# A change to a kernel

A Trainium2 kernel in Tile for eight cores. Each change is traced through the code before it is run; then its result is given, and at the end why.

## The inputs

From the reference program:

~~~python
kernel_name = 'mk_seq_postln_d1_jaxref_r2_3c4de4'
_drawn_inputs = setup_float32
def setup_float32(seed: int=0):
    np.random.seed(seed)
    _w = jnp.asarray
    def _L0_attn_setup():
        import jax, jax.numpy as jnp
        import numpy as np
        B, S, D_IN, D_H = (8, 1024, 512, 512)
        LR = 0.01
        key = jax.random.key(0)
        ks = jax.random.split(key, 6)
        return {'in_seq': jax.random.normal(ks[0], (B, S, D_IN), jnp.float32), 'theta_K': jax.random.normal(ks[1], (D_H, D_IN), jnp.float32) * 0.02, 'theta_V': jax.random.normal(ks[2], (D_H, D_IN), jnp.float32) * 0.02, 'theta_Q': jax.random.normal(ks[3], (D_H, D_IN), jnp.float32) * 0.02, 'W0': jax.random.normal(ks[4], (D_H, D_H), jnp.float32) * 0.02, 'b0': jnp.zeros((D_H,), jnp.float32)}
    _L0_attn_in = _L0_attn_setup()
    def _L0_ffn_setup():
        import jax, jax.numpy as jnp
        import numpy as np
        E = 8
        K = 2
        key = jax.random.key(0)
        ks = jax.random.split(key, 8)
        B, T, d = (4, 1024, 512)
        h = 4 * d // E
        s = 0.02
        X = jax.random.normal(ks[0], (B, T, d), jnp.float32)
        routing_W = jax.random.normal(ks[1], (E, d), jnp.float32) * s
        expert_bias = jnp.zeros((E,), jnp.float32)
        sW1 = jax.random.normal(ks[2], (d, h), jnp.float32) * s
        sb1 = jnp.zeros((h,), jnp.float32)
        sW2 = jax.random.normal(ks[3], (h, d), jnp.float32) * s
        sb2 = jnp.zeros((d,), jnp.float32)
        rW1 = jax.random.normal(ks[4], (E, d, h), jnp.float32) * s
        rb1 = jnp.zeros((E, h), jnp.float32)
        rW2 = jax.random.normal(ks[5], (E, h, d), jnp.float32) * s
        rb2 = jnp.zeros((E, d), jnp.float32)
        return dict(X=X, routing_W=routing_W, expert_bias=expert_bias, sW1=sW1, sb1=sb1, sW2=sW2, sb2=sb2, rW1=rW1, rb1=rb1, rW2=rW2, rb2=rb2)
    _L0_ffn_in = _L0_ffn_setup()
    _d = {'L0_attn_in_seq': _L0_attn_in['in_seq'], 'L0_attn_theta_K': _L0_attn_in['theta_K'], 'L0_attn_theta_V': _L0_attn_in['theta_V'], 'L0_attn_theta_Q': _L0_attn_in['theta_Q'], 'L0_attn_W0': _L0_attn_in['W0'], 'L0_attn_b0': _L0_attn_in['b0'], 'L0_ffn_routing_W': _L0_ffn_in['routing_W'], 'L0_ffn_expert_bias': _L0_ffn_in['expert_bias'], 'L0_ffn_sW1': _L0_ffn_in['sW1'], 'L0_ffn_sb1': _L0_ffn_in['sb1'], 'L0_ffn_sW2': _L0_ffn_in['sW2'], 'L0_ffn_sb2': _L0_ffn_in['sb2'], 'L0_ffn_rW1': _L0_ffn_in['rW1'], 'L0_ffn_rb1': _L0_ffn_in['rb1'], 'L0_ffn_rW2': _L0_ffn_in['rW2'], 'L0_ffn_rb2': _L0_ffn_in['rb2']}
    _x0 = _d['L0_attn_in_seq']
    _d['L0_attn_in_seq'] = jax.random.normal(jax.random.fold_in(jax.random.key(0), 1), (2, 4096, 512), dtype=_x0.dtype)
    del _x0
    return _d
def setup_float32(seed=0):
    import zlib
    import numpy as np
    out = dict(_drawn_inputs(seed))
    spreads = {'L0_attn_b0': (0.0, 0.1),
     'L0_ffn_expert_bias': (0.0, 0.1),
     'L0_ffn_sb1': (0.0, 0.506),
     'L0_ffn_sb2': (0.0, 0.1),
     'L0_ffn_rb1': (0.0, 0.324),
     'L0_ffn_rb2': (0.0, 0.1)}
    factors = {'L0_attn_theta_K': 3.154, 'L0_attn_theta_V': 3.217}
    for name, (base, spread) in spreads.items():
        noise = np.random.default_rng([zlib.crc32(name.encode()), seed]).standard_normal(out[name].shape)
        drawn = base * np.exp(spread * noise) if base else spread * noise
        out[name] = jnp.asarray(drawn.astype(out[name].dtype))
    for name, factor in factors.items():
        out[name] = (out[name] * factor).astype(out[name].dtype)
    return out
def setup_inputs():
    return {k: jnp.asarray(v).astype(jnp.bfloat16) for k, v in setup_float32(0).items()}
~~~

## The kernel

This version passes the check below. Lines that stand in the diff are not repeated here, as marked.

~~~python
import concourse.bass as bass
import concourse.tile as tile
from concourse import mybir
from concourse.libnrt import PhysicalAddress, get_dma_mask_from_physical, logical_to_physical_core_id
BF = mybir.dt.bfloat16
F32 = mybir.dt.float32
U32 = mybir.dt.uint32
ALU = mybir.AluOpType
ACT = mybir.ActivationFunctionType
P = 128
NB = 8
T = NB * P
D = 512
KC = 4
H = 256
E = 8
BETA = 0.01 * 2.0 / D
EPS = 1e-5
GROUPS = [list(range(8))]
SF = KC * 513 + 8
AF = 2 * KC * P + P
def input_shard_spec():
    seg = ("core_b", "hbm")
    return {
        "L0_attn_in_seq": ("core_a", seg, None),
        "L0_attn_theta_V": (seg, None),
        "L0_attn_W0": (seg, None),
        "L0_attn_b0": (seg,),
    }
NARM = 512
def _target(arm, rank):
    lg = arm.logical - arm.logical % 8 + rank
    ph = logical_to_physical_core_id(lg, arm.node_id_4, trn_type="TRN2")
    return ph, PhysicalAddress.from_phys(ph, node_id=arm.node_id_4)
def _engines(arm, ph):
    return [e for e in range(16) if get_dma_mask_from_physical(arm.pa.phys, ph) >> e & 1]
def _mask(engines):
    return sum(1 << e for e in engines)
def kernel(tc, ins, outs):
    nc = tc.nc
# ... lines 41 to 53 stand in the diff
                nc.scalar.activation(dst, src, ACT.Copy, scale=scale, bias=bias or 0.0)
        else:
            if scale is None:
                nc.vector.tensor_copy(dst, src)
            elif bias is None:
# ... lines 59 to 71 stand in the diff
        W1 = const.tile([P, 9, KC, H], BF, name="W1")
        W2 = const.tile([P, 9, 2, D], BF, name="W2")
        b1 = const.tile([P, 18], F32, name="b1")
        b2 = const.tile([16, D], BF, name="b2")
        rWT = const.tile([P, KC, E], BF, name="rWT")
        eb = const.tile([1, E], BF, name="eb")
        ident = const.tile([P, P], BF, name="ident")
        ones = const.tile([P, P], BF, name="ones")
        sAll = const.tile([P, 4, SF], BF, name="sAll")
        rcv = const.tile([P, 4, AF], BF, name="rcv")
        cc = es.enter_context(tc.collective(
            replica_groups=GROUPS, sems=2 + NPIECE,
            shared_outs=[sAll[:], rcv[:]] + [r[:, :, :, :] for r in res_out]))
        def to_group(dst_of, src_of, sem):
            for arm in tc.SwitchCoreId([mybir.EngineType.Pool], n=NARM):
                rank = arm.logical % 8
                for c in range(4):
                    ph, pa = _target(arm, rank - rank % 4 + c)
                    cc.remote_dma(dst_of(rank % 4), src_of(c), remote_sem=sem, pid=pa.pnc, routing_id=pa.rid,
                                  dma_engine_mask=_mask(_engines(arm, ph)))
        wk = es.enter_context(tc.tile_pool(name="wk", bufs=2))
        at = tc.tile_pool(name="attn", bufs=1)
        ap_ = at.__enter__()
        thK = ap_.tile([P, KC, D], BF, name="thK")
        thQ = ap_.tile([P, KC, D], BF, name="thQ")
        thV = ap_.tile([P, D], BF, name="thV")
        W0 = ap_.tile([P, D], BF, name="W0")
        b0 = ap_.tile([1, P], BF, name="b0")
        nhalf = const.tile([P, 1], F32, name="nhalf")
        nc.gpsimd.memset(nhalf[:], -0.5)
        xv = x_in[0].rearrange("(n p) d -> p n d", p=P)
        def ld_x(eng, i):
            eng.dma_start(out=xh[:, i, 0:D], in_=xv[:, i, :])
        ld_x(nc.sync, 0)
        nc.scalar.dma_start(out=thK[:], in_=ins["L0_attn_theta_K"][:, :].rearrange("(c p) d -> p c d", p=P))
        for i in range(1, NB):
            ld_x(nc.sync, i)
        nc.scalar.dma_start(out=W0[:], in_=ins["L0_attn_W0"][:, :])
        nc.scalar.dma_start(out=thV[:], in_=ins["L0_attn_theta_V"][:, :])
        nc.scalar.dma_start(out=b0[:], in_=ins["L0_attn_b0"][None, :])
        nc.sync.dma_start(out=thQ[:], in_=ins["L0_attn_theta_Q"][:, :].rearrange("(c p) d -> p c d", p=P))
        nc.sync.dma_start(out=W1[:, 0:8], in_=ins["L0_ffn_rW1"][:, :, :].rearrange("e (c p) h -> p e c h", p=P))
        nc.sync.dma_start(out=W1[:, 8], in_=ins["L0_ffn_sW1"][:, :].rearrange("(c p) h -> p c h", p=P))
        nc.sync.dma_start(out=W2[:, 0:8], in_=ins["L0_ffn_rW2"][:, :, :].rearrange("e (c p) d -> p e c d", p=P))
        nc.sync.dma_start(out=W2[:, 8], in_=ins["L0_ffn_sW2"][:, :].rearrange("(c p) d -> p c d", p=P))
        nc.sync.dma_start(out=b2[0:8, :], in_=ins["L0_ffn_rb2"][:, :])
        nc.sync.dma_start(out=b2[8:9, :], in_=ins["L0_ffn_sb2"][None, :])
        nc.sync.dma_start(out=eb[:], in_=ins["L0_ffn_expert_bias"][None, :])
        nc.gpsimd.memset(ones[:], 1.0)
# ... lines 121 to 131 stand in the diff
        def transpose_to(dst, srcs):
# ... lines 133 to 147 stand in the diff
            for m in range(KC):
                a = pst()
                for k in range(KC):
# ... lines 151 to 206 stand in the diff
            TT2 = inv.tile([P, NB, P], BF, name="TT2", tag="TT")
            for h in range(2):
                js = range(4 * h, 4 * h + 4)
# ... lines 210 to 247 stand in the diff
            for (c0, c1) in halves:
# ... lines 249 to 255 stand in the diff
                mm(a[:, c:c + 1], lhsT=Kh[:, i, c * P:(c + 1) * P], rhs=Zx[:, i, D:D + 1], start=(i == 0), stop=(i == NB - 1))
        for i in range(NB):
            mm(a[:, 4:5], lhsT=ones[:], rhs=Zx[:, i, D:D + 1], start=(i == 0), stop=(i == NB - 1))
# ... lines 259 to 329 stand in the diff
            nc.vector.bn_stats(stt[:], y)
            nc.vector.bn_aggr(mv[:, 0:2], stt[:])
            nc.vector.tensor_scalar(mv[:, 1:2], mv[:, 1:2], EPS, None, op0=ALU.add)
            nc.gpsimd.tensor_tensor(mv[:, 2:3], mv[:, 1:2], nhalf[:, 0:1], op=ALU.pow)
# ... lines 334 to 341 stand in the diff
            tb = slice(i * P, (i + 1) * P)
# ... lines 343 to 352 stand in the diff
        for i in range(NB):
            attn_out(i)
            if i >= 2:
                attn_T(i - 2)
        b1r = wk.tile([18, P], BF, name="b1r", bufs=1)
        nc.sync.dma_start(out=b1r[0:16, :], in_=ins["L0_ffn_rb1"][:, :].rearrange("e (c p) -> (e c) p", p=P))
        nc.sync.dma_start(out=b1r[16:18, :], in_=ins["L0_ffn_sb1"][:].rearrange("(c p) -> c p", p=P))
        rWr = wk.tile([E, D], BF, name="rWr", bufs=1)
        nc.sync.dma_start(out=rWr[:], in_=ins["L0_ffn_routing_W"][:, :])
        t = pst((P, 18), BF)
        nc.tensor.transpose(t[:], b1r[:], ident[0:18, 0:18])
        nc.vector.tensor_copy(b1[:], t[:])
        t = pst((P, KC, E), BF)
        for k in range(KC):
            nc.tensor.transpose(t[:, k, :], rWr[:, k * P:(k + 1) * P], ident[0:E, 0:E])
        nc.vector.tensor_copy(rWT[:], t[:])
        inv_p.__exit__(None, None, None)
        at.__exit__(None, None, None)
        fp = es.enter_context(tc.tile_pool(name="ffn", bufs=1))
        gate = fp.tile([P, NB, E], F32, name="gate")
        mask = fp.tile([P, NB, E], F32, name="mask")
        cmb = fp.tile([P, NB, 16], BF, name="cmb")
        cT = fp.tile([16, T], BF, name="cT")
        cbc = fp.tile([P, E, T], BF, name="cbc")
        res = fp.tile([P, NB, D], BF, name="res")
        iota8 = fp.tile([P, E], F32, name="iota8")
        nc.gpsimd.iota(iota8[:], pattern=[[1, E]], base=0, channel_multiplier=0, allow_small_or_imprecise_dtypes=True)
        nc.gpsimd.memset(cmb[:], 0.0)
        nc.gpsimd.memset(cmb[:, :, 8:9], 1.0)
        hs = [fp.tile([P, 18, 512], BF, name="hs%d" % n) for n in range(2)]
        def gate_h(n, e, m):
            q = 2 * e + m
            nc.vector.tensor_tensor(hs[n][:, q, :], hs[n][:, q, :], cbc[:, e, n * 512:(n + 1) * 512], op=ALU.mult)
        def ffn1(n, e, gated=True):
            for m in range(2):
                a = pst()
                for k in range(KC):
                    mm(a[:], lhsT=W1[:, e, k, m * P:(m + 1) * P], rhs=x2T[:, k, n * 512:(n + 1) * 512],
                       start=(k == 0), stop=(k == KC - 1))
                q = 2 * e + m
                nc.scalar.activation(hs[n][:, q, :], a[:], ACT.Silu, bias=b1[:, q:q + 1])
                if e < 8 and gated:
                    gate_h(n, e, m)
        def routing(blocks):
            i0, i1 = blocks[0], blocks[-1] + 1
            a = pst((P, len(blocks), E))
            for i in blocks:
                tb = slice(i * P, (i + 1) * P)
                for k in range(KC):
                    mm(a[:, i - i0, :], lhsT=x2T[:, k, tb], rhs=rWT[:, k, :], start=(k == 0), stop=False)
                mm(a[:, i - i0, :], lhsT=ones[0:1, :], rhs=eb[:], start=False, stop=True)
            nc.vector.tensor_copy(L[:, i0:i1, :], a[:])
            for i in blocks:
                m8 = wk.tile([P, 8], F32, name="m8", tag="m8")
                i8 = wk.tile([P, 8], U32, name="i8", tag="i8")
                f8 = wk.tile([P, 8], F32, name="f8", tag="f8")
                nc.vector.max(m8[:], L[:, i, :])
                nc.vector.max_index(i8[:], m8[:], L[:, i, :])
                nc.vector.tensor_copy(f8[:], i8[:])
                nc.vector.tensor_scalar(mask[:, i, :], iota8[:], f8[:, 0:1], None, op0=ALU.is_equal)
                nc.vector.scalar_tensor_tensor(out=mask[:, i, :], in0=iota8[:], scalar=f8[:, 1:2], in1=mask[:, i, :],
                                               op0=ALU.is_equal, op1=ALU.add)
        def combine_T():
            for h in range(2):
                t = pst((16, 4, P), BF)
                for q in range(4):
                    nc.tensor.transpose(t[:, q, :], cmb[:, 4 * h + q, :], ident[:])
                nc.vector.tensor_copy(cT[:, h * 512:(h + 1) * 512], t[:].rearrange("p a b -> p (a b)"))
            cdr = nc.dram_tensor("cdr", [E, T], BF)
            for h in range(2):
                nc.sync.dma_start(out=cdr[:, h * 512:(h + 1) * 512], in_=cT[0:E, h * 512:(h + 1) * 512])
                nc.sync.dma_start(out=cbc[:, :, h * 512:(h + 1) * 512],
                                  in_=cdr[:, h * 512:(h + 1) * 512].partition_broadcast(P))
        ov = out[:, :, :].rearrange("b s d -> (b s) d").rearrange("(r n p) d -> r n p d", r=8, p=P)
# ... lines 427 to 433 stand in the diff
                    cc.wait_inc(sem, 3 * 16 + 4 * 8, acquire=[res_out[q][:, :, :, :]])
                    nc.sync.dma_start(out=ov[1:8, q * BP:(q + 1) * BP], in_=res_out[q][:, :, :, :])
                else:
                    ph, pa = _target(arm, 0)
                    cc.remote_dma(res_out[q][rank - 1].rearrange("n p d -> p n d"), src, remote_sem=sem,
                                  pid=pa.pnc, routing_id=pa.rid, dma_engine_mask=_mask(_engines(arm, ph)))
        def ffn2(i):
            n = i // 4
            a = pst()
            o = (i - 4 * n) * P
            for q in [16, 17] + list(range(16)):
                mm(a[:], lhsT=hs[n][:, q, o:o + P], rhs=W2[:, q // 2, q % 2, :], start=(q == 16), stop=False)
            mm(a[:], lhsT=cT[0:9, i * P:(i + 1) * P], rhs=b2[0:9, :], start=False, stop=True)
            y = wk.tile([P, D], F32, name="y", tag="y", bufs=3)
            nc.vector.tensor_tensor(y[:], a[:], x2[:, i, :], op=ALU.add)
            layernorm(res[:, i, :], y[:])
        routing([0, 1, 2, 3])
        attn_T(6)
        ffn1(0, 8)
        attn_T(7)
        routing([4, 5, 6, 7])
        nc.scalar.activation(gate[:], L[:], ACT.Softplus)
        nc.scalar.activation(gate[:], gate[:], ACT.Sqrt)
        nc.vector.tensor_tensor(cmb[:, :, 0:8], gate[:], mask[:], op=ALU.mult)
        ffn1(0, 0, False)
        ffn1(0, 1, False)
        combine_T()
        for e in range(2):
            for m in range(2):
                gate_h(0, e, m)
        for e in range(2, 8):
            ffn1(0, e)
        ffn1(1, 8)
        for i in range(4):
            ffn2(i)
            if i % BP == BP - 1:
                send(i // BP)
        for e in range(8):
            ffn1(1, e)
        for i in range(4, 8):
            ffn2(i)
            if i % BP == BP - 1:
                send(i // BP)
        man.close()
~~~

## The check

Each version is built for the chip and then run in the instruction-level simulator with its race detector on. The run must end, and the outputs must be finite and agree with the reference within bounds. A version can fail by a data race, a semaphore race, a deadlock, NaN or inf, wrong values, a read of memory that it has not written, or a refusal by the build. The simulator fills memory that was never written with NaN and refuses most reads of bytes that still belong to an earlier tile. Tile gives a tile its slot at its first write; tiles of one tag take their slots in the order in which the code first writes them, while other ready work may be reordered; a deadlock over slots is found when the kernel is built. The race detector takes semaphore waits and drains, with what follows from them, as order. Queue order serves between TensorE's matmuls and transposes, except in the row-tile case below; on another engine it does not order a compute instruction's write after an earlier compute instruction's read, whatever the distance. It also counts as data races, when nothing orders them, two engines on one PSUM bank and 32-partition quadrant, reads included; two matmuls from different row tiles of one tiling mode into one bank and quadrant; and two Pool instructions in which different Q7 cores both read or both write the same 16 partitions, the cores being counted from each operand's start partition. A wait on an engine's compute instruction covers its earlier compute instructions. Most reads of SBUF or PSUM bytes last written under another tensor's name are refused, padding included.

## Change 1, to the kernel above

~~~diff
--- before.py
+++ after.py
@@ -41,13 +41,17 @@
     out = outs[0]
     mm = nc.tensor.matmul
     x_in = ins["L0_attn_in_seq"]
-    NPIECE = 4
+    NPIECE = 8
     BP = NB // NPIECE
     res_out = [nc.dram_tensor("res_all%d" % q, [7, BP, P, D], BF) for q in range(NPIECE)]
-    flip = [0]
-    def evac(dst, src, scale=None, bias=None):
-        flip[0] ^= 1
-        if flip[0]:
+    import contextlib
+    from collections import deque
+    load = {"A": 0.0, "D": 0.0}
+    def evac(dst, src, scale=None, bias=None, eng=None, us=0.5):
+        if eng is None:
+            eng = "A" if load["A"] <= load["D"] else "D"
+        load[eng] += us * (1.0 if eng == "A" else 1.3)
+        if eng == "A":
             if scale is None:
                 nc.scalar.copy(dst, src)
             else:
@@ -59,13 +63,43 @@
                 nc.vector.tensor_scalar(dst, src, scale, None, op0=ALU.mult)
             else:
                 nc.vector.tensor_scalar(dst, src, scale, bias, op0=ALU.mult, op1=ALU.add)
-    import contextlib
+    class Filler:
+        def __init__(self):
+            self.q = deque()
+        def add(self, name, gen):
+            self.q.append((name, gen))
+        def run(self, us):
+            while self.q and us > 0:
+                try:
+                    us -= next(self.q[0][1])
+                except StopIteration:
+                    self.q.popleft()
+        def need(self, name):
+            while any(n == name for n, _ in self.q):
+                self.run(0.01)
+        def settle(self):
+            if self.q:
+                for _ in self.q[0][1]:
+                    pass
+                self.q.popleft()
+        def drain(self):
+            while self.q:
+                self.run(1.0)
+    fill = Filler()
     es = contextlib.ExitStack()
     with es:
         const = es.enter_context(tc.tile_pool(name="const", bufs=1))
-        ps = es.enter_context(tc.tile_pool(name="ps", bufs=8, space=bass.MemoryType.PSUM))
+        ps = es.enter_context(tc.tile_pool(name="ps", bufs=5, space=bass.MemoryType.PSUM))
+        fil_p = tc.tile_pool(name="psf", bufs=3, space=bass.MemoryType.PSUM)
+        psf = [fil_p.__enter__()]
+        man = es.enter_context(contextlib.ExitStack())
+        man.enter_context(tc.manual_schedule(engines={mybir.EngineType.PE}))
         def pst(shape=(P, 512), dt=F32):
             return ps.tile(list(shape), dt, name="acc", tag="acc")
+        def psfill(shape=(P, 512), dt=F32):
+            if psf[0] is None:
+                return pst(shape, dt)
+            return psf[0].tile(list(shape), dt, name="fil", tag="fil")
         xh = const.tile([P, NB, D + 1], BF, name="xh")
         x2 = const.tile([P, NB, D], BF, name="x2")
         x2T = const.tile([P, KC, T], BF, name="x2T")
@@ -121,11 +155,11 @@
         nc.gpsimd.memset(xh[:, :, D:D + 1], 1.0)
         nc.gpsimd.affine_select(out=ident[:], in_=ones[:], pattern=[[-1, P]], compare_op=ALU.is_equal,
                                 fill=0.0, base=0, channel_multiplier=1)
-        maskS = ap_.tile([P, P], F32, name="maskS")
+        maskS = ap_.tile([P, 4, P], F32, name="maskS")
         maskP = ap_.tile([P, P], F32, name="maskP")
         nc.gpsimd.memset(maskS[:], -BETA)
         nc.gpsimd.memset(maskP[:], BETA)
-        nc.gpsimd.affine_select(out=maskS[:], in_=maskS[:], pattern=[[1, P]], compare_op=ALU.is_gt,
+        nc.gpsimd.affine_select(out=maskS[:], in_=maskS[:], pattern=[[0, 4], [1, P]], compare_op=ALU.is_gt,
                                 fill=0.0, base=0, channel_multiplier=-1)
         nc.gpsimd.affine_select(out=maskP[:], in_=maskP[:], pattern=[[1, P]], compare_op=ALU.is_ge,
                                 fill=0.0, base=0, channel_multiplier=-1)
@@ -133,15 +167,23 @@
             t = pst((P, len(srcs), P), BF)
             for k, s in enumerate(srcs):
                 nc.tensor.transpose(t[:, k, :], s, ident[:])
-            evac(dst, t[:])
-        xT = ap_.tile([P, KC, T], BF, name="xT")
+            evac(dst, t[:], us=0.35)
+        def transpose_fill(dst, srcs):
+            t = psfill((P, len(srcs), P), BF)
+            for k, s in enumerate(srcs):
+                nc.tensor.transpose(t[:, k, :], s, ident[:])
+                if k < len(srcs) - 1:
+                    yield 0.07
+            evac(dst, t[:], us=0.35)
+            yield 0.07
+        xT = ap_.tile([P, KC, T], BF, name="xT", tag="xT")
         thKT = ap_.tile([P, KC, D], BF, name="thKT", tag="thT")
         for i in range(NB):
             transpose_to(xT[:, :, i * P:(i + 1) * P], [xh[:, i, k * P:(k + 1) * P] for k in range(KC)])
             if i == 1:
                 for c in range(KC):
                     transpose_to(thKT[:, :, c * P:(c + 1) * P], [thK[:, c, k * P:(k + 1) * P] for k in range(KC)])
-        KT = ap_.tile([P, KC, T], BF, name="KT")
+        KT = ap_.tile([P, KC, T], BF, name="KT", tag="KT")
         Kh = ap_.tile([P, NB, D + 1], BF, name="Kh", tag="Kh")
         nc.gpsimd.memset(Kh[:, :, D:D + 1], 1.0)
         for n in range(2):
@@ -151,56 +193,110 @@
                     mm(a[:], lhsT=thKT[:, k, m * P:(m + 1) * P], rhs=xT[:, k, n * 512:(n + 1) * 512],
                        start=(k == 0), stop=(k == KC - 1))
                 evac(KT[:, m, n * 512:(n + 1) * 512], a[:])
+        ident4 = ap_.tile([P, 4, P], BF, name="ident4")
+        nident = ap_.tile([P, P], BF, name="nident")
+        for q in range(4):
+            nc.gpsimd.tensor_copy(ident4[:, q, :], ident[:])
+        nc.gpsimd.tensor_scalar(nident[:], ident[:], -1.0, None, op0=ALU.mult)
+        AT = ap_.tile([P, 36 * P], BF, name="AT", tag="AT")
+        PT = ap_.tile([P, 36 * P], BF, name="PT")
+        QT = ap_.tile([P, KC, T], BF, name="QT")
+        thQT = ap_.tile([P, KC, D], BF, name="thQT", tag="thT")
+        Zx = ap_.tile([P, NB, D + 1], BF, name="Zx")
+        wcol = ap_.tile([P, NB], F32, name="wcol")
         w0T = ap_.tile([P, KC, P], BF, name="w0T")
-        thVT = ap_.tile([P, KC, P], BF, name="thVT")
-        transpose_to(w0T[:], [W0[:, k * P:(k + 1) * P] for k in range(KC)])
-        transpose_to(thVT[:], [thV[:, k * P:(k + 1) * P] for k in range(KC)])
-        Est = ap_.tile([P, KC, P], F32, name="Est")
-        Wst = ap_.tile([P, KC, P], F32, name="Wst")
-        bst = ap_.tile([P, P], F32, name="bst")
-        a = pst((P, KC, P))
-        for c in range(KC):
-            for k in range(KC):
-                mm(a[:, c, :], lhsT=thK[:, k, c * P:(c + 1) * P], rhs=w0T[:, k, :], start=(k == 0), stop=(k == KC - 1))
-        nc.vector.tensor_tensor(Est[:], thVT[:], a[:], op=ALU.subtract)
-        nc.vector.tensor_copy(Wst[:], w0T[:])
-        a = pst((P, P))
-        mm(a[:], lhsT=ones[0:1, :], rhs=b0[:], start=True, stop=True)
-        nc.vector.tensor_copy(bst[:], a[:])
-        AT = ap_.tile([P, 36 * P], BF, name="AT", tag="AT")
         def tri(t, j, t0, w):
             o = (NB * j - j * (j - 1) // 2) * P + t0 - j * P
             return t[:, o:o + w]
-        def tri_scores(dst, lT, rT, scale, mask):
-            for j in range(NB):
-                t0 = j * P
-                a = pst((P, P))
-                for k in range(KC):
-                    mm(a[:], lhsT=lT[:, k, t0:t0 + P], rhs=rT[:, k, t0:t0 + P], start=(k == 0), stop=(k == KC - 1))
-                nc.vector.scalar_tensor_tensor(out=tri(dst, j, t0, P), in0=a[:], scalar=1.0, in1=mask[:],
-                                               op0=ALU.add, op1=ALU.mult)
+        def f_off(dst, lT, rT, scale, j, t0, w):
+            a = psfill((P, w))
+            for k in range(KC):
+                mm(a[:], lhsT=lT[:, k, j * P:(j + 1) * P], rhs=rT[:, k, t0:t0 + w], start=(k == 0), stop=(k == KC - 1))
+                if k < KC - 1:
+                    yield 0.25 * w / 512
+            evac(tri(dst, j, t0, w), a[:], scale, scale, us=0.45 * w / 512 + 0.05)
+            yield 0.25 * w / 512
+        def offs(name, dst, lT, rT, scale):
             for j in range(NB):
                 t0 = (j + 1) * P
                 while t0 < T:
                     w = min(512, T - t0)
-                    a = pst((P, w))
-                    for k in range(KC):
-                        mm(a[:], lhsT=lT[:, k, j * P:(j + 1) * P], rhs=rT[:, k, t0:t0 + w],
-                           start=(k == 0), stop=(k == KC - 1))
-                    evac(tri(dst, j, t0, w), a[:], scale, scale)
+                    fill.add("%s%d" % (name, j), f_off(dst, lT, rT, scale, j, t0, w))
                     t0 += w
-        tri_scores(AT, KT, KT, -BETA, maskS)
+        def f_qt(n, m):
+            a = psfill()
+            for k in range(KC):
+                mm(a[:], lhsT=thQT[:, k, m * P:(m + 1) * P], rhs=xT[:, k, n * 512:(n + 1) * 512],
+                   start=(k == 0), stop=(k == KC - 1))
+                if k < KC - 1:
+                    yield 0.25
+            evac(QT[:, m, n * 512:(n + 1) * 512], a[:])
+            yield 0.25
+        def f_qdiag(j):
+            t0 = j * P
+            a = psfill((P, P))
+            for k in range(KC):
+                mm(a[:], lhsT=KT[:, k, t0:t0 + P], rhs=QT[:, k, t0:t0 + P], start=(k == 0), stop=(k == KC - 1))
+                if k < KC - 1:
+                    yield 0.07
+            nc.vector.scalar_tensor_tensor(out=tri(PT, j, t0, P), in0=a[:], scalar=1.0, in1=maskP[:],
+                                           op0=ALU.add, op1=ALU.mult)
+            load["D"] += 0.25
+            yield 0.07
+        def f_pz(n, m):
+            smax = 4 * (n + 1)
+            a = psfill()
+            for s in range(smax):
+                o = max(0, s * P - n * 512)
+                mm(a[:, o:512], lhsT=Zx[:, s, m * P:(m + 1) * P], rhs=tri(PT, s, n * 512 + o, 512 - o),
+                   start=(s == 0), stop=(s == smax - 1))
+                if s < smax - 1:
+                    yield 0.25 * (512 - o) / 512
+            evac(PZT[:, m, n * 512:(n + 1) * 512], a[:])
+            yield 0.1
+        def f_w():
+            a = psfill((P, NB))
+            for i in range(NB):
+                for s in range(i + 1):
+                    mm(a[:, i:i + 1], lhsT=tri(PT, s, i * P, P), rhs=Zx[:, s, D:D + 1], start=(s == 0), stop=(s == i))
+                    if s < i:
+                        yield 0.06
+                if i < NB - 1:
+                    yield 0.06
+            nc.vector.tensor_scalar(wcol[:], a[:], -1.0, 1.0, op0=ALU.mult, op1=ALU.add)
+            yield 0.06
+        offs("kk", AT, KT, KT, -BETA)
+        for i in range(NB):
+            fill.add("kn", transpose_fill(Kh[:, i, 0:D].rearrange("p (c q) -> p c q", c=KC),
+                                          [KT[:, k, i * P:(i + 1) * P] for k in range(KC)]))
+        fill.add("w0", transpose_fill(w0T[:], [W0[:, k * P:(k + 1) * P] for k in range(KC)]))
+        for c in range(KC):
+            fill.add("thq", transpose_fill(thQT[:, :, c * P:(c + 1) * P], [thQ[:, c, k * P:(k + 1) * P] for k in range(KC)]))
+        for n in range(2):
+            for m in range(KC):
+                fill.add("qt", f_qt(n, m))
+        for j in range(NB):
+            fill.add("qd", f_qdiag(j))
+        offs("qk", PT, KT, QT, BETA)
         inv_p = tc.tile_pool(name="inv", bufs=2)
         inv = inv_p.__enter__()
-        TT = None
         NT = inv.tile([P, NB, P], BF, name="NT", tag="NT")
         Nn = inv.tile([P, NB, P], BF, name="Nn", tag="Nn")
         TT = inv.tile([P, NB, P], BF, name="TT", tag="TT")
-        for j in range(NB):
-            nc.gpsimd.tensor_copy(NT[:, j, :], tri(AT, j, j * P, P))
-            nc.vector.tensor_tensor(TT[:, j, :], tri(AT, j, j * P, P), ident[:], op=ALU.add)
         for h in range(2):
-            transpose_to(Nn[:, 4 * h:4 * h + 4, :], [tri(AT, j, j * P, P) for j in range(4 * h, 4 * h + 4)])
+            a = pst((P, 4, P))
+            for q in range(4):
+                t0 = (4 * h + q) * P
+                for k in range(KC):
+                    mm(a[:, q, :], lhsT=KT[:, k, t0:t0 + P], rhs=KT[:, k, t0:t0 + P], start=(k == 0), stop=(k == KC - 1))
+            hs4 = slice(4 * h, 4 * h + 4)
+            nc.vector.scalar_tensor_tensor(out=NT[:, hs4, :], in0=a[:], scalar=1.0, in1=maskS[:], op0=ALU.add, op1=ALU.mult)
+        fill.run(0.6)
+        for h in range(2):
+            hs4 = slice(4 * h, 4 * h + 4)
+            transpose_to(Nn[:, hs4, :], [NT[:, j, :] for j in range(4 * h, 4 * h + 4)])
+            nc.vector.tensor_tensor(TT[:, hs4, :], NT[:, hs4, :], ident4[:], op=ALU.add)
+            fill.run(0.3)
         for lev in range(6):
             NT2 = inv.tile([P, NB, P], BF, name="NT2", tag="NT")
             Nn2 = inv.tile([P, NB, P], BF, name="Nn2", tag="Nn")
@@ -210,38 +306,67 @@
                 a = pst((P, 4, P))
                 for q, j in enumerate(js):
                     mm(a[:, q, :], lhsT=NT[:, j, :], rhs=Nn[:, j, :], start=True, stop=True)
-                evac(Nn2[:, 4 * h:4 * h + 4, :], a[:])
+                evac(Nn2[:, 4 * h:4 * h + 4, :], a[:], eng="A")
                 if lev < 5:
                     a = pst((P, 4, P))
                     for q, j in enumerate(js):
                         mm(a[:, q, :], lhsT=Nn[:, j, :], rhs=NT[:, j, :], start=True, stop=True)
                     evac(NT2[:, 4 * h:4 * h + 4, :], a[:])
+                fill.run(0.25)
             for h in range(2):
                 js = range(4 * h, 4 * h + 4)
                 a = pst((P, 4, P))
                 for q, j in enumerate(js):
                     mm(a[:, q, :], lhsT=Nn2[:, j, :], rhs=TT[:, j, :], start=True, stop=True)
                 nc.vector.tensor_tensor(TT2[:, 4 * h:4 * h + 4, :], a[:], TT[:, 4 * h:4 * h + 4, :], op=ALU.add)
+                load["D"] += 0.6
+                fill.run(0.25)
             NT, Nn, TT = NT2, Nn2, TT2
-        Zx = ap_.tile([P, NB, D + 1], BF, name="Zx")
         halves = [(0, 256), (256, 513)]
+        accs = {}
+        def z_pre(i):
+            for h, (c0, c1) in enumerate(halves):
+                a = accs[i, h] = pst((P, c1 - c0))
+                for j in range(i - 1):
+                    mm(a[:], lhsT=tri(AT, j, i * P, P), rhs=Zx[:, j, c0:c1], start=(j == 0), stop=False)
+                    yield 0.13
         for i in range(NB):
-            for (c0, c1) in halves:
+            if i > 0:
+                fill.need("kk%d" % (i - 1))
+            pre = z_pre(i + 1) if i + 1 < NB else iter(())
+            rs = []
+            for h, (c0, c1) in enumerate(halves):
                 if i == 0:
-                    rhs = xh[:, 0, c0:c1]
-                else:
-                    a = pst((P, c1 - c0))
-                    for j in range(i):
-                        mm(a[:], lhsT=tri(AT, j, i * P, P), rhs=Zx[:, j, c0:c1], start=(j == 0), stop=(j == i - 1))
-                    r = inv.tile([P, 257], BF, name="r", tag="r", bufs=4)
-                    nc.vector.tensor_tensor(r[:, 0:c1 - c0], a[:], xh[:, i, c0:c1], op=ALU.add)
-                    rhs = r[:, 0:c1 - c0]
+                    rs.append(xh[:, 0, c0:c1])
+                    continue
+                if i == 1:
+                    accs[i, h] = pst((P, c1 - c0))
+                a = accs[i, h]
+                mm(a[:], lhsT=tri(AT, i - 1, i * P, P), rhs=Zx[:, i - 1, c0:c1], start=(i == 1), stop=True)
+                r = inv.tile([P, 257], BF, name="r", tag="r", bufs=4)
+                nc.vector.tensor_tensor(r[:, 0:c1 - c0], a[:], xh[:, i, c0:c1], op=ALU.add)
+                rs.append(r[:, 0:c1 - c0])
+            def gap(us):
+                for _ in range(8):
+                    if us <= 0:
+                        return
+                    c = next(pre, None)
+                    if c is None:
+                        break
+                    us -= c
+                fill.run(us)
+            if i > 0:
+                gap(0.45)
+            for h, (c0, c1) in enumerate(halves):
                 a2 = pst((P, c1 - c0))
-                mm(a2[:], lhsT=TT[:, i, :], rhs=rhs, start=True, stop=True)
+                mm(a2[:], lhsT=TT[:, i, :], rhs=rs[h], start=True, stop=True)
                 nc.scalar.copy(Zx[:, i, c0:c1], a2[:])
-        for i in range(NB):
-            transpose_to(Kh[:, i, 0:D].rearrange("p (c q) -> p c q", c=KC),
-                         [KT[:, k, i * P:(i + 1) * P] for k in range(KC)])
+                load["A"] += 0.3
+                load["D"] += 0.35
+            gap(0.35)
+            for _ in pre:
+                pass
+        fill.need("kn")
         sS = ap_.tile([P, SF], BF, name="sS")
         nc.gpsimd.memset(sS[:, KC * 513:], 0.0)
         for c in range(KC):
@@ -249,7 +374,7 @@
                 a = pst((P, c1 - c0))
                 for i in range(NB):
                     mm(a[:], lhsT=Zx[:, i, c * P:(c + 1) * P], rhs=Kh[:, i, c0:c1], start=(i == 0), stop=(i == NB - 1))
-                evac(sS[:, c * 513 + c0:c * 513 + c1], a[:], BETA)
+                evac(sS[:, c * 513 + c0:c * 513 + c1], a[:], BETA, us=0.3)
         a = pst((P, 8))
         for c in range(KC):
             for i in range(NB):
@@ -259,71 +384,88 @@
         nc.vector.tensor_scalar(sS[:, KC * 513:KC * 513 + 5], a[:, 0:5], BETA, None, op0=ALU.mult)
         to_group(lambda r: sAll[:, r, :], lambda c: sS[:], cc.sems[0])
         cc.wait_inc(cc.sems[0], 64, acquire=[sAll[:]], expected_ns=7000)
+        PZT = ap_.tile([P, KC, T], BF, name="PZT", tag="AT")
+        for n in range(2):
+            for m in range(KC):
+                fill.add("pz", f_pz(n, m))
+        fill.add("w", f_w())
+        fill.run(3.0)
+        fill.need("w0")
+        fill.settle()
+        psf[0] = None
+        fil_p.__exit__(None, None, None)
+        st_p = tc.tile_pool(name="pstate", bufs=1, space=bass.MemoryType.PSUM)
+        pss = st_p.__enter__()
+        Ep = pss.tile([P, KC, P], F32, name="Ep")
+        Wp = pss.tile([P, KC, P], F32, name="Wp")
+        bp = pss.tile([P, P], F32, name="bp")
+        nw0T = inv.tile([P, KC, P], BF, name="nw0T", bufs=1)
+        nc.gpsimd.tensor_scalar(nw0T[:], w0T[:], -1.0, None, op0=ALU.mult)
+        for c in range(KC):
+            mm(Ep[:, c, :], lhsT=thV[:, c * P:(c + 1) * P], rhs=ident[:], start=(c == 0), stop=False, skip_group_check=True)
+            for k in range(KC):
+                mm(Ep[:, c, :], lhsT=thK[:, k, c * P:(c + 1) * P], rhs=nw0T[:, k, :], start=False, stop=(k == KC - 1),
+                   skip_group_check=True)
+        for c in range(KC):
+            mm(Wp[:, c, :], lhsT=W0[:, c * P:(c + 1) * P], rhs=ident[:], start=(c == 0), stop=True, skip_group_check=True)
+        mm(bp[:], lhsT=ones[0:1, :], rhs=b0[:], start=True, stop=True)
         sMy = sAll
         snd = ap_.tile([P, 4, AF], BF, name="snd", tag="Kh")
+        s1f = inv.tile([P, 3, 8], F32, name="s1f", bufs=1)
+        Dg = inv.tile([P, 3, 5, P], BF, name="Dg", bufs=1)
         for j in range(4):
             Wb = snd[:, j, 0:512].rearrange("p (c q) -> p c q", c=KC)
             Eb = snd[:, j, 512:1024].rearrange("p (c q) -> p c q", c=KC)
-            nc.vector.tensor_copy(Eb, Est[:])
-            nc.scalar.copy(Wb, Wst[:])
-            nc.vector.tensor_copy(snd[:, j, 1024:1152], bst[:])
+            bb = snd[:, j, 1024:1152]
+            nc.scalar.copy(Eb[:, 0:2, :], Ep[:, 0:2, :])
+            nc.vector.tensor_copy(Eb[:, 2:4, :], Ep[:, 2:4, :])
+            nc.vector.tensor_copy(bb, bp[:])
+            nc.scalar.copy(Wb, Wp[:])
+            if j == 0:
+                fill.run(4.5)
             if j < 3:
-                a = pst((P, KC, P))
+                nc.vector.tensor_scalar(s1f[:, j, 0:5], sMy[:, j, KC * 513:KC * 513 + 5], -1.0, None, op0=ALU.mult)
+                for c in range(5):
+                    nc.gpsimd.tensor_scalar(Dg[:, j, c, :], ident[:], s1f[:, j, c:c + 1], None, op0=ALU.mult)
+                fill.run(0.4)
+                Bn = inv.tile([P, KC, P], BF, name="Bn", tag="Bn")
+                for h in range(2):
+                    a = pst((P, 2, P))
+                    for q in range(2):
+                        c = 2 * h + q
+                        for k in range(KC):
+                            mm(a[:, q, :], lhsT=sMy[:, j, k * 513 + c * P:k * 513 + (c + 1) * P], rhs=Eb[:, k, :],
+                               start=(k == 0), stop=False)
+                        mm(a[:, q, :], lhsT=Dg[:, j, c, :], rhs=bb, start=False, stop=True)
+                    if h == 0:
+                        nc.scalar.activation(Bn[:, 0:2, :], a[:], ACT.Copy, scale=-1.0)
+                    else:
+                        nc.vector.tensor_scalar(Bn[:, 2:4, :], a[:], -1.0, None, op0=ALU.mult)
+                for k in range(KC):
+                    mm(bp[:], lhsT=sMy[:, j, k * 513 + 512:k * 513 + 513].to_broadcast([P, P]), rhs=Eb[:, k, :],
+                       start=False, stop=False, skip_group_check=True)
+                mm(bp[:], lhsT=Dg[:, j, 4, :], rhs=bb, start=False, stop=True, skip_group_check=True)
+                fill.run(0.3)
                 for c in range(KC):
                     for k in range(KC):
-                        mm(a[:, c, :], lhsT=sMy[:, j, k * 513 + c * P:k * 513 + (c + 1) * P], rhs=Eb[:, k, :],
-                           start=(k == 0), stop=(k == KC - 1))
-                ab = pst((P, P))
-                for k in range(KC):
-                    mm(ab[:], lhsT=sMy[:, j, k * 513 + 512:k * 513 + 513].to_broadcast([P, P]), rhs=Eb[:, k, :],
-                       start=(k == 0), stop=(k == KC - 1))
-                s1f = inv.tile([P, 8], F32, name="s1f", tag="s1f")
-                nc.vector.tensor_scalar(s1f[:, 0:5], sMy[:, j, KC * 513:KC * 513 + 5], -1.0, None, op0=ALU.mult)
-                Bm = inv.tile([P, KC, P], F32, name="Bm", tag="Bm")
-                Bb = inv.tile([P, KC, P], BF, name="Bb", tag="Bb")
-                for c in range(KC):
-                    nc.vector.scalar_tensor_tensor(out=Bm[:, c, :], in0=bst[:], scalar=s1f[:, c:c + 1], in1=a[:, c, :],
-                                                   op0=ALU.mult, op1=ALU.add)
-                nc.scalar.copy(Bb[:], Bm[:])
-                a = pst((P, KC, P))
-                for c in range(KC):
-                    for k in range(KC):
-                        mm(a[:, c, :], lhsT=thK[:, k, c * P:(c + 1) * P], rhs=Bb[:, k, :], start=(k == 0), stop=(k == KC - 1))
-                nc.vector.tensor_tensor(Est[:], Est[:], a[:], op=ALU.subtract)
-                nc.gpsimd.tensor_tensor(Wst[:], Wst[:], Bm[:], op=ALU.add)
-                nc.vector.scalar_tensor_tensor(out=ab[:], in0=bst[:], scalar=s1f[:, 4:5], in1=ab[:], op0=ALU.mult, op1=ALU.add)
-                nc.vector.tensor_tensor(bst[:], bst[:], ab[:], op=ALU.add)
+                        mm(Ep[:, c, :], lhsT=thK[:, k, c * P:(c + 1) * P], rhs=Bn[:, k, :], start=False, stop=(k == KC - 1),
+                           skip_group_check=True)
+                mm(Wp[:], lhsT=nident[:], rhs=Bn[:], start=False, stop=True, skip_group_check=True)
         to_group(lambda r: rcv[:, r, :], lambda c: snd[:, c, :], cc.sems[1])
         cc.wait_inc(cc.sems[1], 64, acquire=[rcv[:]], expected_ns=4500)
         st = rcv
-        thQT = ap_.tile([P, KC, D], BF, name="thQT", tag="thT")
-        for c in range(KC):
-            transpose_to(thQT[:, :, c * P:(c + 1) * P], [thQ[:, c, k * P:(k + 1) * P] for k in range(KC)])
-        QT = ap_.tile([P, KC, T], BF, name="QT")
-        for n in range(2):
-            for m in range(KC):
-                a = pst()
-                for k in range(KC):
-                    mm(a[:], lhsT=thQT[:, k, m * P:(m + 1) * P], rhs=xT[:, k, n * 512:(n + 1) * 512],
-                       start=(k == 0), stop=(k == KC - 1))
-                evac(QT[:, m, n * 512:(n + 1) * 512], a[:])
-        PT = ap_.tile([P, 36 * P], BF, name="PT")
-        tri_scores(PT, KT, QT, BETA, maskP)
-        PZT = ap_.tile([P, KC, T], BF, name="PZT", tag="AT")
-        wrow = ap_.tile([1, T], BF, name="wrow")
-        for n in range(2):
-            smax = 4 * (n + 1)
-            for m in range(KC + 1):
-                lo, hi = (m * P, (m + 1) * P) if m < KC else (D, D + 1)
-                a = pst((hi - lo, 512))
-                for s in range(smax):
-                    o = max(0, s * P - n * 512)
-                    mm(a[:, o:512], lhsT=Zx[:, s, lo:hi], rhs=tri(PT, s, n * 512 + o, 512 - o),
-                       start=(s == 0), stop=(s == smax - 1))
-                if m < KC:
-                    evac(PZT[:, m, n * 512:(n + 1) * 512], a[:])
-                else:
-                    nc.scalar.activation(wrow[:, n * 512:(n + 1) * 512], a[:], ACT.Copy, scale=-1.0, bias=1.0)
+        st_p.__exit__(None, None, None)
+        fill.drain()
+        xbs = [ap_.tile([P, 4, D], F32, name="xb%d" % h, tag=("xT", "KT")[h]) for h in range(2)]
+        for i in range(NB):
+            xbv = xbs[i // 4][:, i % 4, :].rearrange("p (c q) -> p c q", c=KC)
+            if i < 3:
+                nc.vector.scalar_tensor_tensor(out=xbv, in0=st[:, :, 1024:1152], scalar=wcol[:, i:i + 1],
+                                               in1=xh[:, i, 0:D].rearrange("p (c q) -> p c q", c=KC),
+                                               op0=ALU.mult, op1=ALU.add)
+            else:
+                nc.scalar.activation(xbv, st[:, :, 1024:1152], ACT.Copy, scale=wcol[:, i:i + 1])
+                nc.gpsimd.tensor_tensor(xbs[i // 4][:, i % 4, :], xbs[i // 4][:, i % 4, :], xh[:, i, 0:D], op=ALU.add)
         def layernorm(dst, y):
             stt = wk.tile([P, 6], F32, name="stt", tag="stt", bufs=4)
             mv = wk.tile([P, 4], F32, name="mv", tag="mv", bufs=4)
@@ -334,8 +476,6 @@
             nc.vector.scalar_tensor_tensor(out=mv[:, 3:4], in0=mv[:, 0:1], scalar=-1.0, in1=mv[:, 2:3],
                                            op0=ALU.mult, op1=ALU.mult)
             nc.scalar.activation(dst, y, ACT.Identity, bias=mv[:, 3:4], scale=mv[:, 2:3])
-        man = es.enter_context(contextlib.ExitStack())
-        man.enter_context(tc.manual_schedule(engines={mybir.EngineType.PE}))
         L = wk.tile([P, NB, E], F32, name="L", bufs=1)
         def attn_out(i):
             a = pst()
@@ -343,10 +483,9 @@
             for k in range(KC):
                 mm(a[:], lhsT=QT[:, k, tb], rhs=st[:, :, k * P:(k + 1) * P], start=(k == 0), stop=False)
             for k in range(KC):
-                mm(a[:], lhsT=PZT[:, k, tb], rhs=st[:, :, 512 + k * P:512 + (k + 1) * P], start=False, stop=False)
-            mm(a[:], lhsT=wrow[:, tb], rhs=st[0:1, :, 1024:1152], start=False, stop=True)
+                mm(a[:], lhsT=PZT[:, k, tb], rhs=st[:, :, 512 + k * P:512 + (k + 1) * P], start=False, stop=(k == KC - 1))
             y = wk.tile([P, D], F32, name="y", tag="y", bufs=3)
-            nc.vector.tensor_tensor(y[:], a[:], xh[:, i, 0:D], op=ALU.add)
+            nc.vector.tensor_tensor(y[:], a[:], xbs[i // 4][:, i % 4, :], op=ALU.add)
             layernorm(x2[:, i, :], y[:])
         def attn_T(i):
             transpose_to(x2T[:, :, i * P:(i + 1) * P], [x2[:, i, k * P:(k + 1) * P] for k in range(KC)])
@@ -427,7 +566,7 @@
         def send(q):
             sem = cc.sems[2 + q]
             src = res[:, q * BP:(q + 1) * BP, :]
-            nc.sync.dma_start(out=ov[0, q * BP:(q + 1) * BP].rearrange("n p d -> p n d"), in_=src)
+            nc.scalar.dma_start(out=ov[0, q * BP:(q + 1) * BP].rearrange("n p d -> p n d"), in_=src)
             for arm in tc.SwitchCoreId([mybir.EngineType.Pool, mybir.EngineType.SP], n=NARM):
                 rank = arm.logical % 8
                 if rank == 0:
~~~

### Trace

1. Hunks in order.
 - `NPIECE` goes 4 to 8, so `BP` is 1, `res_out` holds eight tensors and `sems` is 10.
 - `evac` chooses its engine by a load count, and a `Filler` queue of generators is added.
 - PSUM is split into `ps` (5) and `psf` (3). `manual_schedule` for PE starts at the top.
 - `maskS` becomes `[P,4,P]`; `xT` and `KT` get tags.
 - Triangle scores, Q and PZ work become fillers. The diagonal goes straight into `NT`.
 - The Z solve prefetches partial sums with `z_pre`.
 - `Est`, `Wst`, `bst` become PSUM tiles `Ep`, `Wp`, `bp`, updated by matmul.
 - `wrow` becomes `wcol`; the bias term and residual are precombined into `xbs`.
 - The local output DMA moves from SP to ACT.

2. PSUM banks. `ps` has 5 and `psf` 3, together 8. Before `pstate`, the code runs `fill.settle()`, sets `psf[0] = None` and exits `fil_p`. `settle` finishes the head generator; `run` only advances `self.q[0]`, so no other generator can be half done. `Ep` and `Wp` are 4*128*4 = 2048 bytes, a bank each, and `bp` is padded to one. The total is 8 again, and later fillers use `pst`.

3. Can slots of `acc` deadlock in the Z loop, with PE fixed in code order?
 - i=0: `z_pre(1)` has `range(0)`, so it makes two tiles and writes neither. They take no slot, and `if i == 1` makes the real ones.
 - i=1: the two accumulators are written and read into `r`. The gap then writes `accs[2,0]`, followed by the two `a2` tiles and the rest of `pre`.
 - i=4: `z_pre(5)` has 4 matmuls per half; `gap(0.45)` issues four, the rest come after `a2`.
 - i=7: `pre` is empty.

 At most two prefetch accumulators stay open while other tiles rotate through three slots. Those are freed by DVE or ACT reads of matmuls already issued. Each `pst` is called just before its first write. No cycle arises.

4. Is the sum in Z complete? For block i, `z_pre` covers j = 0..i-2, starting at j=0, and the last matmul uses j = i-1 with `start=(i == 1)`. For i=2 that is j=0 with start, then j=1 without. For i=7 it is j=0..5, then 6. The sum is whole. `AT` columns: at trip i, `fill.need("kk%d" % (i - 1))` has emitted kk0..kk(i-1), while `z_pre(i+1)` reads j up to i-1. Every block read was written earlier in program order. The unwritten diagonal of `AT` is never read, since `Nn` and `TT` now come from `NT`.

5. Filler order. The queue is kk, kn, w0, thq, qt, qd, qk, then pz and w. `thQT` is written before `f_qt`, `QT` before `f_qdiag`, and `PT` diagonals and off-diagonals before `f_pz`. `need("kn")` precedes the `Kh` reads of `sS`, and `need("w0")` precedes `nw0T`. `fill.drain()` comes before `attn_out`. In `f_pz` with n=1, s=7 gives o=384 and `tri(PT, 7, 896, 128)`, the last block. In `f_w` a column's group ends before the next one's start clears the bank's bits, so finished columns stay intact.

6. Shared slots. `PZT` takes `AT`'s slot; the last `AT` reads are in the Z loop, before the pz fillers. `snd` takes `Kh`'s after the `sS` matmuls. `thQT` takes `thKT`'s after the K projection. `xb0` and `xb1` take `xT` and `KT`, 8192 bytes each either way, after `drain`. Every byte of `xbs` is written per i before `attn_out(i)` reads it.

7. Do `start` flags on `Ep` corrupt it? Only `start=(c == 0)` clears. The Trainium skill's PSUM page says a `first_mm` clears bits over the whole bank, and a later write without it overwrites where the bit is clear and adds where it is set. So c=1's first matmul overwrites its own columns, and its four k matmuls add. `Wp` follows the same pattern and `bp` has one start. The later j updates use `start=False` onto set bits. VectorE and ScalarE only read these banks.

8. Algebra of the update. Old: Bm = a + s1f*bst with s1f = -s; E -= thK^T Bm; W += Bm; b += s1f4*b + ab. New: `Dg` is diag(s1f), the PSUM `a` holds Bm, `Bn` = -Bm, `Ep` gains thK^T Bn, `Wp` gains -I*Bn = Bm, and `bp` gains the broadcast sum plus diag*bb. These agree. `Eb` and `bb` are copied before the updates, and the matmuls read those copies. The extra bf16 rounding of bb and Bn is small, and the running state remains fp32.

9. Is there a bank conflict at `Ep`? `nc.scalar.copy(Eb[:, 0:2, :], Ep[:, 0:2, :])` and `nc.vector.tensor_copy(Eb[:, 2:4, :], Ep[:, 2:4, :])` read one bank from two engines. Tile serializes two engines' accesses to one bank within a tensor, so these are ordered, and the following PE writes to `Ep` wait as well. The `Bn` halves read separate tiles.

10. Bias term. Old: `wrow` times `st[0:1]`. New: a per-partition `wcol` times `st[:, :, 1024:1152]` needs b to be equal on all partitions. `bp` starts as ones times b0, the broadcast lhsT gives equal rows, and column 4 of `a` comes from `ones`, so its scalar is equal everywhere. `wcol` = 1 - sum, as before. The Copy with `scale=wcol[:, i:i + 1]` is legal: ACTIVATE takes a [128,1] scale pointer. The Pool add touches SBUF only.

11. SBUF: roughly 89 KB const, 8 KB wk, 84 KB attn and 21.5 KB inv make about 203 KB against about 212,800 bytes. Net growth is negative because `Est`, `Wst`, `wrow`, `Bm` and `Bb` are gone.

12. Output pieces. `i % 1 == 0` sends after every block, q=0..7, with semaphores `2 + q` up to 9. The threshold 3*16+4*8 = 80 depends on engine masks, not piece size; each semaphore serves one piece. `ov[1:8, q:q+1]` matches `[7,1,P,D]`. The ACT DMA reads `res` after its layernorm through Tile's dependency.

13. Weighing. No step ended in a fault. The riskiest access is the accumulation into persistent `Ep`/`Wp` banks read by two engines between updates. It is closed by `start=(c == 0)` on one first matmul per bank and by same-bank ordering within a tensor. What remains is builder treatment of unwritten tiles and of `psf` closing while SBUF pools stay open; unwritten `NT2` at lev 5 already occurs. The forecast is a pass.

Verdict before the run: it passes the check (chance of passing: 82 in 100).

### Result

The version passed the check.

## Why change 1 passed

A near version deadlocked:

~~~text
concourse.bass_interp.DeadlockException: Deadlock detected!
Core 0, ins I-3057, BassTilePoolBoundary (release boundary of pool psf) from kernel.py::390 deadlocked waiting for instruction I-3098, InstMatmult from kernel.py::225 to complete in instruction I-3057
Core 0, ins I-3057, BassTilePoolBoundary (release boundary of pool psf) from kernel.py::390 deadlocked waiting for instruction I-3099, InstTensorCopy from kernel.py::61 to complete in instruction I-3057
[cut]
~~~

From that version to this one:

~~~diff
--- before.py
+++ after.py
@@ -78,4 +78,9 @@
             while any(n == name for n, _ in self.q):
                 self.run(0.01)
+        def settle(self):
+            if self.q:
+                for _ in self.q[0][1]:
+                    pass
+                self.q.popleft()
         def drain(self):
             while self.q:
@@ -199,5 +204,4 @@
         thQT = ap_.tile([P, KC, D], BF, name="thQT", tag="thT")
         Zx = ap_.tile([P, NB, D + 1], BF, name="Zx")
-        PZT = ap_.tile([P, KC, T], BF, name="PZT", tag="AT")
         wcol = ap_.tile([P, NB], F32, name="wcol")
         w0T = ap_.tile([P, KC, P], BF, name="w0T")
@@ -381,4 +385,5 @@
         to_group(lambda r: sAll[:, r, :], lambda c: sS[:], cc.sems[0])
         cc.wait_inc(cc.sems[0], 64, acquire=[sAll[:]], expected_ns=7000)
+        PZT = ap_.tile([P, KC, T], BF, name="PZT", tag="AT")
         for n in range(2):
             for m in range(KC):
@@ -387,4 +392,5 @@
         fill.run(3.0)
         fill.need("w0")
+        fill.settle()
         psf[0] = None
         fil_p.__exit__(None, None, None)
@@ -397,9 +403,10 @@
         nc.gpsimd.tensor_scalar(nw0T[:], w0T[:], -1.0, None, op0=ALU.mult)
         for c in range(KC):
-            mm(Ep[:, c, :], lhsT=thV[:, c * P:(c + 1) * P], rhs=ident[:], start=True, stop=False)
+            mm(Ep[:, c, :], lhsT=thV[:, c * P:(c + 1) * P], rhs=ident[:], start=(c == 0), stop=False, skip_group_check=True)
             for k in range(KC):
-                mm(Ep[:, c, :], lhsT=thK[:, k, c * P:(c + 1) * P], rhs=nw0T[:, k, :], start=False, stop=(k == KC - 1))
+                mm(Ep[:, c, :], lhsT=thK[:, k, c * P:(c + 1) * P], rhs=nw0T[:, k, :], start=False, stop=(k == KC - 1),
+                   skip_group_check=True)
         for c in range(KC):
-            mm(Wp[:, c, :], lhsT=W0[:, c * P:(c + 1) * P], rhs=ident[:], start=True, stop=True)
+            mm(Wp[:, c, :], lhsT=W0[:, c * P:(c + 1) * P], rhs=ident[:], start=(c == 0), stop=True, skip_group_check=True)
         mm(bp[:], lhsT=ones[0:1, :], rhs=b0[:], start=True, stop=True)
         sMy = sAll
~~~

The easiest place to break was closing pool `psf` while a filler is only partly emitted. `fill.run(3.0)` stops at a time budget, so it can leave a generator that has written its `psfill` tile without its last matmuls or its `evac`. `fill.settle()` runs that head generator to its end before `psf[0] = None` and `fil_p.__exit__(None, None, None)`. Since `run` only advances `self.q[0]`, no other generator can hold a `psf` tile, and later ones go to `pst`.

The near version lacked `fill.settle()`. Its message shows the release boundary of pool `psf` (I-3057) waiting for a matmul I-3098 and a copy I-3099, both numbered after it. Counted from the printed hunks, line 225 is the matmul of `f_qt` and line 61 the `tensor_copy` in `evac`, so these are the end of a half-emitted `f_qt` on the closed pool's tile. PE is under `manual_schedule`, so its later matmul cannot move ahead of PE work that needs the banks freed by the boundary; the full cycle is cut from the message.

The same edit moved the creation of `PZT` and set `start=(c == 0)` on `Ep` and `Wp`. The printed lines of the message name neither. By the skill page on PSUM, a first matmul clears the bits of the whole bank, so `start=True` per 128-column block would have made the first later `start=False` update overwrite the state in all but the last block; that version was not run that far.

On a chip. No chip run of this version is shown, and a pass in the simulator leaves that open.

The trace in hindsight. The forecast was right. Step 2 decided it: `settle` finishes the head generator and no other can be half done, which is exactly what the near version lacked. Step 7 closed the second real risk, the bank-wide clear.

Step 3 is false in one trip: "the gap then writes `accs[2,0]`" at i=1. There `z_pre(2)` runs `range(1)` for each of two halves, 0.13 each, so `gap(0.45)` takes both and writes `accs[2,0]` and `accs[2,1]` before the `a2` tiles; no "rest of `pre`" remains. The bound of two open accumulators still stands.

Step 11's SBUF total can be recounted from the printed tiles, since every marked gap stands in the diff; step 12's engine masks were taken as given. The result settles step 13's doubts on unwritten tiles and the `psf` close.

To carry over. When generators that allocate from a pool are interleaved by a time budget, check that whichever one is half emitted is run to its end before that pool is closed; for a PSUM state kept across updates, check that only the first matmul in each bank and 32-partition quadrant sets start.
